# A change to a kernel

A Trainium2 kernel in raw Bass. Each change is traced through the code before it is run; then its result is given, and at the end why.

## The inputs

From the reference program:

~~~python
kernel_name = 'mk_metaformer_d1_conv_nchw384_r2_755444'
~~~

The reference program's inputs, by name, type and shape:

~~~text
x: float32 [16, 192, 32, 32]
L0_conv_weight: float32 [192, 1, 7, 7]
L0_ffn_W1: float32 [768, 192]
L0_ffn_b1: float32 [768]
L0_ffn_W2: float32 [192, 768]
L0_ffn_b2: float32 [192]
~~~

## The kernel

This version passes the check below.

~~~python
import concourse.bass as bass
from concourse import mybir
from contextlib import ExitStack
F32 = mybir.dt.float32
F16 = mybir.dt.float16
ALU = mybir.AluOpType
ACT = mybir.ActivationFunctionType
AX = mybir.AxisListType
RMAX = bass.bass_isa.ReduceOp.max
P = 128
B, C, H, W = 16, 192, 32, 32
PIX = H * W
HID = 4 * C
KS, PAD = 7, 3
GROUPS = 5
C1 = C - P
PAIRS = B // 2
CHUNKS = (2, 3, 3)
FIRST = (0, CHUNKS[0], CHUNKS[0] + CHUNKS[1])
QW = 32
HALF = PIX // 2
QTR = HALF // 2
HROWS = H // 2
TILES = B
JOBS = 2 * TILES
TW = 3 * HALF
NST = 3 * HROWS
DEV = 4
CUN = 4
UNITS = 32 // CUN
SLOT0 = (2 * CHUNKS[0] + 3, 2 * (CHUNKS[0] + CHUNKS[1]) + 3, TILES + 2 * CHUNKS[0])
SLOTF = TILES + 2 * (CHUNKS[0] + CHUNKS[1])
WITH = tuple(z - a for a, z in zip(SLOT0, SLOT0[1:] + (SLOTF,)))
PW = 3 * PIX
XSC, WSC = 16.0, 256.0
QB, QEPS = 128.0, 1e-5
CLIP = 127.99999237060547
HSC = 256.0
MT = HID // P
MH = MT // 2
RP1 = HID // GROUPS // 3
RP2 = C // GROUPS
FT = (B // GROUPS * GROUPS) * 2
GT = FT // GROUPS
LAST = FT - GT
OW = HALF + QTR
YR, Y2R = 8, 8
LAGA = GT
LAG2 = LAGA + 1
LAGE = LAG2 + 1
LAGF = LAGE + GT
LEAD = 2
RW = 64
PREP = 3 + 2 + MT
KP = 2 * KS
def build(nc, x, cw, w1, b1, w2, b2, out):
    ctx = ExitStack()
    with ctx:
        arena = ctx.enter_context(nc.sbuf_tensor("arena", [P, 51712], F32))
        def view(at, words, dt=F32):
            v = arena[:, at:at + words]
            return v if dt == F32 else v.bitcast(dt)
        def sb(name, shape, dt=F32):
            return ctx.enter_context(nc.sbuf_tensor(name, shape, dt))
        def sem(name):
            return ctx.enter_context(nc.semaphore(name))
        ker_d = nc.dram_tensor("ker_d", (C // 2, RW, 2 * KP), F16).ap()
        band_d = nc.dram_tensor("band_d", (C // 2, QW, QW * 2 * KP), F16).ap()
        wt_d = nc.dram_tensor("wt_d", (P, 2 * HID + MT * C), F16).ap()
        x1_d = nc.dram_tensor("x1_d", (B, C, PIX), F32).ap()
        tn_d = nc.dram_tensor("tn_d", (B, C, PIX), F32).ap()
        R0 = DEV * TW
        R1 = R0 + CHUNKS[0] * PW
        R3 = R1 + max(CHUNKS[:2]) * PW
        R2 = R3 + CHUNKS[2] * PW
        A2 = R2 + max(CHUNKS[1:]) * PW
        A3 = A2 + 2 * 2 * 2 * QW * 4 * KP // 2
        assert A3 + 3 * TW == 51712
        def split_pairs(at, pairs):
            return [view(at + e * pairs * PW // 2, pairs * PW // 2, F16)
                    .rearrange("p (k s h i) -> p k s h i", k=pairs, s=3, h=H) for e in range(2)]
        XC = [view(a, k * PW).rearrange("p (k s n) -> p k s n", k=k, s=3)
              for a, k in zip((R0, R1, R2), CHUNKS)]
        XN = [split_pairs(a, k) for a, k in zip((R1, R2, R3), CHUNKS)]
        BD = view(A2, A3 - A2, F16).rearrange("p (g r c j k) -> p g r c j k", g=2, r=2, c=P, j=2)
        STG = view(A3, 3 * TW).rearrange("p (r s n) -> p r s n", r=3, s=3)
        DV = view(0, DEV * TW).rearrange("p (r s n) -> p r s n", r=DEV, s=3)
        w1f = view(R3, GROUPS * 3 * C).rearrange("p (g n) -> p g n", g=GROUPS)
        at = R3 + GROUPS * 3 * C
        w1s = view(at, GROUPS * 3 * C // 2, F16).rearrange("p (g r c) -> p g r c", g=GROUPS, r=3)
        at += GROUPS * 3 * C // 2
        w2f = view(at, GROUPS * HID).rearrange("p (g n) -> p g n", g=GROUPS)
        at += GROUPS * HID
        w2s = view(at, GROUPS * HID // 2, F16).rearrange("p (g m f) -> p g m f", g=GROUPS, m=MT)
        at += GROUPS * HID // 2
        kraw = view(at, 98)[0:C // 2].rearrange("p (s a b) -> p s a b", s=2, a=KS)
        kacc = view(at + 98, 98)[0:C // 2].rearrange("p (s a b) -> p s a b", s=2, a=KS)
        kpad = view(at + 196, 896, F16)[0:C // 2].rearrange("p (t s k) -> p t s k", t=RW, s=2)
        ones = view(at + 1092, P)
        assert at + 1220 <= A2
        WTN = 2 * HID + MT * C
        at = A2
        def weights(v):
            return (v[:, 0:HID], v[:, HID:2 * HID], v[:, 2 * HID:WTN].rearrange("p (m c) -> p m c", m=MT))
        wtb = view(R3, WTN // 2, F16)
        W1P, W1Q, W2P = weights(wtb)
        TAW = view(at, 2 * HALF).rearrange("p (r n) -> p r n", r=2)
        TA = view(at, 2 * HALF, F16).rearrange("p (r n) -> p r n", r=2)
        at += 2 * HALF
        TB = view(at, 2 * (HALF + 1), F16).rearrange("p (r n) -> p r n", r=2)
        at += 2 * (HALF + 1) + 2
        HI = view(at, MT * HALF, F16).rearrange("p (r m n) -> p r m n", r=2, m=MT)
        at += MT * HALF
        WT = view(at, WTN // 2, F16)
        W1A, W1B, W2T = weights(WT)
        at += WTN // 2
        assert at <= A3
        Y = view(R0, YR * MT * HALF).rearrange("p (r m n) -> p r m n", r=YR, m=MT)
        assert R0 + YR * MT * HALF == R2
        Y2 = view(R2, Y2R * OW).rearrange("p (r n) -> p r n", r=Y2R)
        XO = view(R2 + Y2R * OW, 2 * OW).rearrange("p (r n) -> p r n", r=2)
        assert (Y2R + 2) * OW <= A2 - R2
        assert LAST % YR == 0 and GT == YR - 2 and GT * OW <= 2 * MT * HALF
        SPARE = view(R0 + GT * MT * HALF, GT * OW).rearrange("p (r n) -> p r n", r=GT)
        sumlo = sb("sumlo", [P, P])
        sumhi = sb("sumhi", [P, P])
        sumall = sb("sumall", [P, P])
        ident = sb("ident", [P, P], F16)
        b1s = sb("b1s", [P, MT])
        b2s = sb("b2s", [P, 2])
        eps = sb("eps", [P, 2])
        S1 = sb("S1", [P, 2, NST])
        S2 = sb("S2", [P, 2, NST])
        MU = sb("MU", [P, 2, NST])
        SD = sb("SD", [P, 2, NST])
        RS = sb("RS", [P, 2, NST])
        wsum = sb("wsum", [P, 2 * GROUPS])
        wmean = sb("wmean", [P, 2 * GROUPS])
        am = sb("am", [P, GT])
        am2 = sb("am2", [P, GT])
        gm = sb("gm", [P, 8])
        bank = [ctx.enter_context(nc.psum_tensor(f"bank{i}", [P, 512], F32)) for i in range(5)]
        sqp = ctx.enter_context(nc.psum_tensor("sqp", [P, TW], F32))
        cps = bank[0:4]
        stp = bank[4]
        m1p = bank[0:4]
        m2p = [[bank[4][:, :], sqp[:, 0:512]], [sqp[:, 512:1024], sqp[:, 1024:1536]]]
        t1a = bank[0][:, 0:480].bitcast(F16)
        t1b = bank[1][:, 0:480].bitcast(F16)
        t2 = [bank[2 + m // 3][:, (m % 3) * 96:(m % 3) * 96 + 95].bitcast(F16).rearrange("p (g q) -> p g q", g=GROUPS)
              for m in range(MT)]
        ld_w = sem("ld_w"); ld_k = sem("ld_k"); ld_b = sem("ld_b")
        ld_x = [sem(f"ld_x{i}") for i in range(3)]
        ld_band = [sem(f"ld_band{r}") for r in range(2)]
        st_ker = sem("st_ker"); st_band = sem("st_band"); st_wt = sem("st_wt"); ld_wt = sem("ld_wt")
        st_x1 = sem("st_x1"); st_tn = sem("st_tn")
        consts = sem("consts"); zeroed = sem("zeroed")
        ker_step = sem("ker_step"); bias_step = sem("bias_step")
        prep_sum = sem("prep_sum"); prep_tot = sem("prep_tot"); prep_mean = sem("prep_mean")
        prep_sign = sem("prep_sign"); prep_t = sem("prep_t"); prep_done = sem("prep_done")
        ln = {n: sem(f"ln_{n}") for n in "s1 mps mu d sq s2 vps sd r xn hi lo".split()}
        xb = sem("xb")
        xadd = sem("xadd")
        xt = sem("xt")
        tt = sem("tt")
        conv = sem("conv")
        free = [sem(f"free{i}") for i in range(4)]
        ld_ta = [sem(f"ld_ta{i}") for i in range(2)]
        ld_xo = [sem(f"ld_xo{i}") for i in range(2)]
        ld_xl = sem("ld_xl")
        st_o = [sem(f"st_o{i}") for i in range(2)]
        st_tail = sem("st_tail")
        mm1 = sem("mm1"); ev1 = sem("ev1"); mm2 = [sem("mm2a"), sem("mm2b")]; ev2 = sem("ev2")
        amx = sem("amx"); amx2 = sem("amx2")
        gmx = sem("gmx"); gall = sem("gall"); gsc_t = sem("gsc_t"); gsc = sem("gsc")
        gmx2 = sem("gmx2"); gall2 = sem("gall2"); gsc2_t = sem("gsc2_t"); gsc2 = sem("gsc2")
        gelu = sem("gelu"); hs = sem("hs"); hi2 = sem("hi2"); lo2 = sem("lo2"); lo2v = sem("lo2v")
        clipd = sem("clipd"); fin = sem("fin")
        block = ctx.enter_context(nc.Block())
        def xslab(t, dram):
            k, cols = t // 2, slice((t % 2) * HALF, (t % 2 + 1) * HALF)
            return (dram[2 * k:2 * k + 2, 0:P, cols].rearrange("b c n -> c b n"),
                    dram[2 * k, P:C, cols], dram[2 * k + 1, P:C, cols])
        def load_x(eng, t, slot):
            a, lo, hi = xslab(t, x)
            eng.dma_start(STG[:, slot, 0:2, :], a).then_inc(ld_x[slot], 16)
            eng.dma_start(STG[0:C1, slot, 2, :], lo).then_inc(ld_x[slot], 16)
            eng.dma_start(STG[C1:P, slot, 2, :], hi).then_inc(ld_x[slot], 16)
        def store_tile(eng, t, dst, slot, done):
            a, lo, hi = xslab(t, dst)
            eng.dma_start(a, STG[:, slot, 0:2, :]).then_inc(done, 16)
            eng.dma_start(lo, STG[0:C1, slot, 2, :]).then_inc(done, 16)
            eng.dma_start(hi, STG[C1:P, slot, 2, :]).then_inc(done, 16)
        def chunk_of(t):
            c = max(c for c in range(3) if t // 2 >= FIRST[c])
            return c, t // 2 - FIRST[c]
        def xtile(t):
            c, k = chunk_of(t)
            return XC[c][:, k, :, (t % 2) * HALF:(t % 2 + 1) * HALF]
        def dev(n):
            return DV[:, n % DEV]
        def source(n):
            return dev(n) if 2 * CHUNKS[0] <= n < TILES else xtile(n % TILES)
        def brings(n):
            return n >= TILES + 2 * CHUNKS[0]
        def brought(n):
            return n + 1 if n < TILES else n + 1 - 2 * CHUNKS[0]
        def slot_free(eng, n):
            if n >= DEV:
                eng.wait_ge(ln["lo"], n - DEV + 1)
        def slot(n, stages, channel=None, after=()):
            for i, (stage, lag) in enumerate(stages):
                if 0 <= n - lag < JOBS:
                    stage(n - lag)
                for j in range(CUN):
                    if channel and after[j] == i:
                        channel(j)
        def part(n, e):
            if n < TILES:
                (c, k), h0 = chunk_of(n), (n % 2) * HROWS
                return XN[c][e][:, k, :, h0:h0 + HROWS, :]
            return xtile(n - TILES).bitcast(F16).rearrange("p s (h i e) -> p s h i e", i=QW, e=2)[:, :, :, :, e]
        def rows(v):
            return v.rearrange("p s (h i) -> p s h i", i=QW)
        def per_row(v, par):
            return v[:, par, :].rearrange("p (s h) -> p s h", s=3).unsqueeze(3).to_broadcast([P, 3, HROWS, QW])
        def channel(v, i):
            return v[:, :, :, :, i:i + 1] if isinstance(i, int) else v[:, :, :, :, bass.ds(i, 1)]
        def conv_words(g, chunk, i):
            ns, pairs = 2 - g, CHUNKS[chunk]
            at = 2 * g * pairs * H
            v = XC[chunk][:, :, 2 * g:2 * g + ns, :].rearrange("p k s (h i) -> p k s h i", i=QW)
            return channel(v, i).rearrange("p k s h o -> p k (s h o)"), \
                cps[i % CUN][:, at:at + pairs * ns * H].rearrange("p (k n) -> p k n", k=pairs)
        def low_half(u):
            return Y[:, u % YR, :, :].bitcast(F16).rearrange("p m (n e) -> p m n e", e=2)[:, :, :, 0]
        def low_parts(u):
            if u < LAST:
                return (slice(0, MH), slice(MH, MT)), None
            return (slice(0, 2), slice(2, 4)), slice(4, MT)
        def result(u):
            if u < LAST:
                return XO[:, u % 2, :]
            return SPARE[:, u - LAST, :]
        def halves(dram, b, cols):
            return [dram[b, P:C, cols.start + e * QTR:cols.start + (e + 1) * QTR] for e in range(2)]
        def next_x(eng, n):
            if brings(n + 1) and n + 1 < JOBS:
                eng.wait_ge(xb, brought(n))
                load_x(eng, n + 1 - TILES, 2)
        def results(eng, n):
            if TILES <= n < JOBS:
                eng.wait_ge(xt, n - TILES + 1)
                store_tile(eng, n - TILES, x1_d, 0, st_x1)
            if TILES <= n - 4 < JOBS:
                eng.wait_ge(tt, n - TILES - 3)
                store_tile(eng, n - TILES - 4, tn_d, 1, st_tn)
        @block.sync
        def _(sp):
            sp.dma_start(kraw, cw.rearrange("(p s) o a b -> p (s o) a b", s=2)).then_inc(ld_k, 16)
            for t in range(3):
                load_x(sp, t, t)
            sp.wait_ge(ker_step, 12)
            sp.dma_start(ker_d, kpad.rearrange("p t s k -> p t (s k)")).then_inc(st_ker, 16)
            for g in range(GROUPS):
                sp.dma_start(w1f[0:RP1, g, :], w1[g * 3 * RP1:(g + 1) * 3 * RP1, :]
                             .rearrange("(p r) c -> p (r c)", r=3)).then_inc(ld_w, 16)
                sp.dma_start(w2f[0:RP2, g, :], w2[g * RP2:(g + 1) * RP2, :]).then_inc(ld_w, 16)
            sp.wait_ge(st_ker, 16)
            for n in range(4):
                m0, mn, step = n * (C // 8), C // 8, 2 * KP
                src = bass.AP(ker_d.tensor, (m0 * RW + QW - 1) * step, [[RW * step, mn], [-step, QW], [1, QW * step]])
                sp.dma_start(band_d[m0:m0 + mn, :, :], src).then_inc(st_band, 16)
            sp.dma_start(b1s[:, :], b1.rearrange("(m p) -> p m", p=P), allow_slow_non_contiguous=True).then_inc(ld_b, 16)
            sp.dma_start(b2s[:, 0:1], b2[0:P].rearrange("(p o) -> p o", o=1)).then_inc(ld_b, 16)
            for e in range(2):
                sp.dma_start(b2s[e * C1:(e + 1) * C1, 1:2], b2[P:C].rearrange("(p o) -> p o", o=1)).then_inc(ld_b, 16)
            for t in range(3, SLOT0[0] + 2):
                sp.wait_ge(xb, t - 2)
                load_x(sp, t, t % 3)
            sp.wait_ge(st_band, 64)
            sp.wait_ge(zeroed, 1)
            def load_bands(pair, r, done):
                if done is not None:
                    sp.wait_ge(conv, done)
                for q in range(4):
                    quads = band_d.rearrange("(q m) w n -> q m w n", q=C // QW)[q::4 + q % 2 - q]
                    at = slice(pair, pair + 1) if isinstance(pair, int) else bass.ds(pair, 1)
                    src = quads[0:2, at, :, :].rearrange("g o w n -> w (g o) n")
                    dst = BD[q * QW:(q + 1) * QW, :, r, q * QW:(q + 1) * QW, :, :].rearrange("p g c j k -> p g (c j k)")
                    sp.dma_start(dst, src).then_inc(ld_band[r], 16)
            for r in range(2):
                load_bands(r, r, None)
            for chunk in range(3):
                with sp.Fori(1 if chunk == 0 else 0, UNITS) as m:
                    for r in range(2):
                        load_bands(2 * m + r, r, 4 * m + 2 * r - 2 + 32 * chunk)
            def load_tokens(s):
                b, half, cols = s // 2, s % 2, slice((s % 2) * HALF, (s % 2 + 1) * HALF)
                sp.wait_ge(st_tn, 48 * (b // 2 * 2 + half + 1))
                if s >= 2:
                    sp.wait_ge(mm1, MT * (s - 1))
                sp.dma_start(TAW[:, s % 2, :], tn_d[b, 0:P, cols]).then_inc(ld_ta[s % 2], 16)
                src = tn_d[b, P:C, cols].bitcast(F16)
                sp.dma_start(TB[0:C1, s % 2, 1:1 + 2 * HALF], src).then_inc(ld_ta[s % 2], 16)
                sp.dma_start(TB[C1:P, s % 2, 0:2 * HALF], src).then_inc(ld_ta[s % 2], 16)
            def load_x1(u):
                b, half, cols = u // 2, u % 2, slice((u % 2) * HALF, (u % 2 + 1) * HALF)
                here = ld_xo[u % 2] if u < LAST else ld_xl
                sp.wait_ge(st_x1, 48 * (b // 2 * 2 + half + 1))
                if 2 <= u < LAST:
                    sp.wait_ge(st_o[u % 2], 48 * (u // 2))
                sp.dma_start(result(u)[:, 0:HALF], x1_d[b, 0:P, cols]).then_inc(here, 16)
                for e, src in enumerate(halves(x1_d, b, cols)):
                    sp.dma_start(result(u)[e * C1:(e + 1) * C1, HALF:OW], src).then_inc(here, 16)
            def store(u):
                b, cols = u // 2, slice((u % 2) * HALF, (u % 2 + 1) * HALF)
                sp.wait_ge(fin, u + 1)
                sp.dma_start(out[b, 0:P, cols], result(u)[:, 0:HALF]).then_inc(st_o[u % 2], 16)
                for e, dst in enumerate(halves(out, b, cols)):
                    sp.dma_start(dst, result(u)[e * C1:(e + 1) * C1, HALF:OW]).then_inc(st_o[u % 2], 16)
            sp.wait_ge(conv, 3 * QW)
            sp.wait_ge(st_wt, 16)
            sp.dma_start(WT, wt_d[:, :]).then_inc(ld_wt, 16)
            for s in range(-LEAD, FT + LAGF + 1):
                n = SLOTF + LEAD + s
                next_x(sp, n)
                results(sp, n)
                if 0 <= s + 2 < FT:
                    load_tokens(s + 2)
                if 0 <= s - LAGF - 1 < FT:
                    store(s - LAGF - 1)
                if s == LAST + LAG2 + 1:
                    sp.wait_ge(mm2[1], LAST)
                    for u in range(LAST, FT):
                        load_x1(u)
                if 0 <= s - LAGF + 1 < LAST:
                    if s - LAGF + 1 == 0:
                        sp.wait_ge(tt, TILES)
                    load_x1(s - LAGF + 1)
                if s == LAGF:
                    sp.wait_ge(st_x1, 48 * TILES)
                    sp.dma_start(out[B - 1, :, :], x1_d[B - 1, :, :]).then_inc(st_tail, 16)
            sp.wait_ge(st_tail, 16)
            for e in range(2):
                sp.wait_ge(st_o[e], 48 * (FT // 2))
            sp.wait_ge(st_tn, 48 * TILES)
        @block.gpsimd
        def _(pool):
            pool.memset(ident[:, :], 0.0).then_inc(consts, 1)
            pool.memset(sumlo[:, :], 0.0).then_inc(consts, 1)
            pool.memset(sumhi[:, :], 0.0).then_inc(consts, 1)
            pool.memset(sumall[:, :], 0.0).then_inc(consts, 1)
            pool.memset(ones, 1.0).then_inc(consts, 1)
            pool.memset(eps[:, 0:1], 1e-6 / (XSC * XSC)).then_inc(consts, 1)
            pool.memset(eps[:, 1:2], 1e-5 / (XSC * XSC)).then_inc(consts, 1)
            n = 7
            pool.wait_ge(consts, n)
            pool.affine_select(out=ident[:, :], in_=ident[:, :], compare_op=ALU.not_equal, fill=1.0, base=0,
                               pattern=[[-1, P]], channel_multiplier=1).then_inc(consts, 1)
            n += 1
            for q in range(4):
                for m in (sumall, sumlo if q < 2 else sumhi):
                    v = m[:, :].rearrange("p (a b) -> p a b", b=QW)
                    pool.affine_select(out=v, in_=v, compare_op=ALU.not_equal, fill=1.0, base=-q * QW,
                                       pattern=[[0, 4], [-1, QW]], channel_multiplier=1).then_inc(consts, 1)
                    n += 1
                    pool.wait_ge(consts, n)
            pool.memset(view(A2, A3 - A2), 0.0).then_inc(zeroed, 1)
            def centre(n):
                pool.wait_ge(ln["mu"], n + 1)
                slot_free(pool, n)
                pool.tensor_tensor(out=rows(dev(n)), in0=rows(source(n)), in1=per_row(MU, n % 2),
                                   op=ALU.subtract).then_inc(ln["d"], 1)
            def scale(n):
                pool.wait_ge(ln["r"], n + 1)
                v = rows(dev(n))
                pool.tensor_tensor(out=v, in0=v, in1=per_row(RS, n % 2), op=ALU.mult).then_inc(ln["xn"], 1)
            def low(n):
                if n >= TILES:
                    pool.wait_ge(ln["hi"], n + 1)
                    pool.tensor_tensor(out=part(n, 1), in0=rows(dev(n)), in1=part(n, 0),
                                       op=ALU.subtract).then_inc(ln["lo"], 1)
            stages = ((low, 3), (scale, 2), (centre, 0))
            for n in range(SLOTF):
                slot(n, stages)
            for s in range(-LEAD, FT + LAGF):
                slot(SLOTF + LEAD + s, stages)
                if 1 <= s <= FT and s % GT == 0:
                    g = s // GT - 1
                    pool.wait_ge(gmx, g + 1)
                    pool.partition_all_reduce(gm[:, 1:2], gm[:, 0:1], P, RMAX).then_inc(gall, 1)
                u = s - LAGA
                if 0 <= u < FT:
                    for e, ms in enumerate(low_parts(u)[0]):
                        pool.wait_ge(hi2, 2 * u + 1 + (ms.stop > MH))
                        pool.tensor_tensor(out=low_half(u)[:, ms, :], in0=Y[:, u % YR, ms, :],
                                           in1=HI[:, u % 2, ms, :], op=ALU.subtract).then_inc(lo2, 1)
                u = s - LAGE
                if 0 <= u < FT and u % GT == GT - 1:
                    pool.wait_ge(gmx2, u // GT + 1)
                    pool.partition_all_reduce(gm[:, 5:6], gm[:, 4:5], P, RMAX).then_inc(gall2, 1)
        @block.scalar
        def _(act):
            def stat(dst, src, func, bias=None, **kw):
                def go(o, i, lo, hi):
                    b = {} if bias is None else {"bias": bias[lo:hi, :]}
                    return act.activation(o, i, func, **b, **kw)
                go(dst[:, 0:2 * HROWS], src[:, 0:2 * HROWS], 0, P)
                go(dst[0:C1, 2 * HROWS:NST], src[0:C1, 0:HROWS], 0, C1)
                return go(dst[C1:P, 2 * HROWS:NST], src[C1:P, HROWS:2 * HROWS], C1, P)
            def mean(n):
                act.wait_ge(ln["mps"], n + 1)
                stat(MU[:, n % 2, :], stp[:, (n % 2) * 32:(n % 2) * 32 + 32], ACT.Copy, scale=1.0 / C) \
                    .then_inc(ln["mu"], 1)
            def deviation(n):
                act.wait_ge(ln["vps"], n + 1)
                p = n // TILES
                stat(SD[:, n % 2, :], stp[:, 64 + (n % 2) * 32:96 + (n % 2) * 32], ACT.Sqrt,
                     bias=eps[:, p:p + 1], scale=1.0 / (C * XSC * XSC)).then_inc(ln["sd"], 1)
            def square(n):
                act.wait_ge(ln["d"], n + 1)
                if n >= 1:
                    act.wait_ge(ln["s2"], n)
                act.activation(sqp[:, :].rearrange("p (s n) -> p s n", s=3), dev(n), ACT.Square) \
                    .then_inc(ln["sq"], 1)
            def high(n):
                act.wait_ge(ln["xn"], n + 1)
                if n == 2 * CHUNKS[0]:
                    act.wait_ge(prep_done, PREP)
                if n == 2 * (CHUNKS[0] + CHUNKS[1]):
                    act.wait_ge(st_wt, 16)
                if n >= TILES:
                    act.wait_ge(xt, n - TILES + 1)
                act.activation(part(n, 0), rows(dev(n)), ACT.Copy).then_inc(ln["hi"], 1)
            stages = ((deviation, 2), (high, 3), (square, 1), (mean, 0))
            def signs(g):
                act.activation(w1s[0:RP1, g, :, :], w1f[0:RP1, g, :].rearrange("p (r c) -> p r c", r=3), ACT.Sign,
                               bias=wmean[0:RP1, g:g + 1], scale=1.0).then_inc(prep_sign, 1)
                act.activation(w2s[0:RP2, g, :, :], w2f[0:RP2, g, :].rearrange("p (m f) -> p m f", m=MT), ACT.Sign,
                               bias=wmean[0:RP2, GROUPS + g:GROUPS + g + 1], scale=1.0).then_inc(prep_sign, 1)
            for n in range(SLOT0[0]):
                slot(n, stages)
                if n == 3:
                    act.wait_ge(prep_mean, 2)
                if 3 <= n < 6:
                    for g in range(2 * n - 6, min(2 * n - 4, GROUPS)):
                        signs(g)
            act.wait_ge(prep_done, PREP)
            act.dma_start(wt_d[:, :], wtb).then_inc(st_wt, 16)
            def fetch(n):
                if n + 2 < TILES:
                    act.wait_ge(xb, n)
                    load_x(act, n + 2, (n + 2) % 3)
                next_x(act, n)
            def keep(n):
                results(act, n)
            def evac(chunk, i):
                act.wait_ge(conv, QW * chunk + i + 1)
                for g in range(2):
                    dst, src = conv_words(g, chunk, i)
                    act.activation(dst, src, ACT.Copy, scale=1.0 / (XSC * WSC)).then_inc(free[i % CUN], 1)
            stages = ((deviation, 2), (high, 3), (square, 1), (fetch, 0), (mean, 0), (keep, 0))
            for n in range(SLOT0[0], SLOT0[1]):
                slot(n, stages)
            for chunk in (1, 2):
                for m in range(UNITS):
                    if m < WITH[chunk]:
                        slot(SLOT0[chunk] + m, stages, lambda j: evac(chunk, CUN * m + j), (0, 2, 4, 5))
                    else:
                        for j in range(CUN):
                            evac(chunk, CUN * m + j)
            def hidden(s):
                for m in range(MT):
                    c = s * MT + m
                    act.wait_ge(mm1, c + 1)
                    if m == 0 and s == 0:
                        act.wait_ge(tt, 2 * CHUNKS[0])
                    if m == 0 and s == CHUNKS[0]:
                        act.wait_ge(tt, SLOTF - TILES)
                    if m == 0 and s >= YR:
                        act.wait_ge(mm2[1], s - YR + 1)
                    act.activation(Y[:, s % YR, m, :], m1p[c % 4][:, :], ACT.Identity, bias=b1s[:, m:m + 1],
                                   scale=1.0).then_inc(ev1, 1)
            def gelus(u):
                act.wait_ge(gsc, u // GT + 1)
                act.activation(Y[:, u % YR, :, :], Y[:, u % YR, :, :], ACT.Gelu, scale=gm[:, 3:4]).then_inc(gelu, 1)
            def highs(u):
                for e in range(2):
                    ms = slice(e * MH, (e + 1) * MH)
                    act.wait_ge(hs, 2 * u + e + 1)
                    if u >= 2:
                        act.wait_ge(mm2[1], u - 1)
                    act.activation(HI[:, u % 2, ms, :], Y[:, u % YR, ms, :], ACT.Copy).then_inc(hi2, 1)
            stages = ((deviation, 2), (high, 3), (square, 1), (mean, 0))
            for s in range(-LEAD, FT + LAGF):
                slot(SLOTF + LEAD + s, stages)
                u = s - LAGA
                if 0 <= s < FT and (u < 0 or u % GT == 0):
                    hidden(s)
                if 0 <= u < FT - GT or u == FT - GT:
                    gelus(u)
                if 0 <= s < FT and not (u < 0 or u % GT == 0):
                    hidden(s)
                if FT - GT <= u < FT - 1:
                    gelus(u + 1)
                if 0 <= u < FT:
                    highs(u)
        @block.vector
        def _(dve):
            v = nc.vector
            v.memset(kpad, 0.0).then_inc(ker_step, 1)
            dve.wait_ge(ld_k, 16)
            rev = slice(None, None, -1)
            def rot(s, k):
                w = kraw[:, s, :, :]
                if k == 1:
                    return w[:, :, rev].rearrange("p a b -> p b a")
                if k == 2:
                    return w[:, rev, rev]
                return w[:, rev, :].rearrange("p a b -> p b a")
            n = 1
            for k in (1, 2, 3):
                for s in range(2):
                    v.tensor_tensor(out=kacc[:, s, :, :], in0=(kraw if k == 1 else kacc)[:, s, :, :], in1=rot(s, k),
                                    op=ALU.add).then_inc(ker_step, 1)
                n += 2
                dve.wait_ge(ker_step, n)
            v.tensor_scalar(kacc, kacc, 0.25 * WSC, None, ALU.mult).then_inc(ker_step, 1)
            dve.wait_ge(ker_step, 8)
            kr = kpad.rearrange("p t s (a e) -> p s t a e", e=2)
            t0 = QW - PAD - 1
            ends = [(kacc[:, s, :, :].rearrange("p a b -> p b a")[:, rev, :],
                     kr[:, s, t0:t0 + KS, :, 0], kr[:, s, t0:t0 + KS, :, 1]) for s in range(2)]
            for src, high, low in ends:
                v.tensor_copy(high, src).then_inc(ker_step, 1)
            dve.wait_ge(ker_step, 10)
            for src, high, low in ends:
                v.tensor_tensor(out=low, in0=src, in1=high, op=ALU.subtract).then_inc(ker_step, 1)
            def weight_sums():
                dve.wait_ge(ld_w, 160)
                v.memset(wsum[:, :], 0.0).then_inc(bias_step, 1)
                dve.wait_ge(bias_step, 1)
                v.reduce_sum(wsum[0:RP1, 0:GROUPS], w1f[0:RP1, :, :], axis=AX.X).then_inc(prep_sum, 1)
                v.reduce_sum(wsum[0:RP2, GROUPS:], w2f[0:RP2, :, :], axis=AX.X).then_inc(prep_sum, 1)
            def weight_means():
                dve.wait_ge(prep_tot, 1)
                v.tensor_scalar(wmean[:, 0:GROUPS], bank[0][:, 0:GROUPS], -1.0 / (3 * RP1 * C), None, ALU.mult) \
                    .then_inc(prep_mean, 1)
                v.tensor_scalar(wmean[:, GROUPS:], bank[0][:, GROUPS:2 * GROUPS], -1.0 / (RP2 * HID), None, ALU.mult) \
                    .then_inc(prep_mean, 1)
                dve.wait_ge(ld_b, 64)
                v.tensor_scalar(b1s[:, :], b1s[:, :], XSC, None, ALU.mult).then_inc(bias_step, 1)
                v.tensor_scalar(b2s[:, :], b2s[:, :], HSC, None, ALU.mult).then_inc(bias_step, 1)
                dve.wait_ge(bias_step, 3)
            def weight_copies():
                dve.wait_ge(prep_t, 1)
                v.memset(W1P[:, GROUPS * 3 * RP1:], 0.0).then_inc(prep_done, 1)
                v.memset(W1Q[:, GROUPS * 3 * RP1:], 0.0).then_inc(prep_done, 1)
                v.memset(W2P[:, :, GROUPS * RP2:], 0.0).then_inc(prep_done, 1)
                for dst, src in ((W1P, t1a), (W1Q, t1b)):
                    o = dst[:, 0:GROUPS * 3 * RP1].rearrange("p (g q r) -> p g r q", g=GROUPS, r=3)
                    i = src.rearrange("p (g r q) -> p g r q", g=GROUPS, r=3)[:, :, :, 0:RP1]
                    v.tensor_copy(o, i).then_inc(prep_done, 1)
                dve.wait_ge(prep_t, 2)
                for m in range(MT):
                    v.tensor_copy(W2P[:, m, 0:GROUPS * RP2].rearrange("p (g q) -> p g q", g=GROUPS),
                                  t2[m]).then_inc(prep_done, 1)
            def bring(n):
                if n < TILES:
                    dve.wait_ge(ld_x[n % 3], 48 * (n // 3 + 1))
                    if n >= 2 * CHUNKS[0]:
                        slot_free(dve, n)
                    v.transpose(source(n), STG[:, n % 3, :, :]).then_inc(xb, 1)
                    dve.wait_ge(xb, n + 1)
                elif brings(n):
                    added = n - TILES - 2 * CHUNKS[0] + 1
                    dve.wait_ge(ld_x[2], 48 * (TILES // 3 + added))
                    slot_free(dve, n)
                    v.transpose(dev(n), STG[:, 2, :, :]).then_inc(xb, 1)
                    dve.wait_ge(xb, brought(n))
                    if n in SLOT0 or n == SLOTF:
                        for f in free:
                            dve.wait_ge(f, 2 * UNITS * (chunk_of(n - TILES)[0] + 1))
                    x1 = xtile(n - TILES)
                    v.tensor_tensor(out=x1, in0=x1, in1=dev(n), op=ALU.add).then_inc(xadd, 1)
                    dve.wait_ge(xadd, added)
            def red1(n):
                if n == TILES:
                    for f in free:
                        dve.wait_ge(f, 2 * UNITS)
                v.reduce_sum(S1[:, n % 2, :].rearrange("p (s h) -> p s h", s=3), rows(source(n)), axis=AX.X) \
                    .then_inc(ln["s1"], 1)
                if n >= TILES:
                    if n > TILES:
                        dve.wait_ge(st_x1, 48 * (n - TILES))
                    v.transpose(STG[:, 0, :, :], xtile(n - TILES)).then_inc(xt, 1)
            def red2(n):
                dve.wait_ge(ln["sq"], n + 1)
                v.reduce_sum(S2[:, n % 2, :], sqp[:, :].rearrange("p (a i) -> p a i", i=QW), axis=AX.X) \
                    .then_inc(ln["s2"], 1)
            def recip(n):
                dve.wait_ge(ln["sd"], n + 1)
                v.reciprocal(RS[:, n % 2, :], SD[:, n % 2, :]).then_inc(ln["r"], 1)
            def low(n):
                if n < TILES:
                    dve.wait_ge(ln["hi"], n + 1)
                    v.tensor_tensor(out=part(n, 1), in0=rows(dev(n)), in1=part(n, 0),
                                    op=ALU.subtract).then_inc(ln["lo"], 1)
            def back(n):
                if n >= TILES:
                    dve.wait_ge(ln["lo"], n + 1)
                    if n > TILES:
                        dve.wait_ge(st_tn, 48 * (n - TILES))
                    v.transpose(STG[:, 1, :, :], xtile(n - TILES)).then_inc(tt, 1)
            stages = ((bring, 0), (red1, 0), (back, 4), (low, 3), (recip, 2), (red2, 1))
            def add_conv(i):
                dve.wait_ge(conv, i + 1)
                for g in range(2):
                    xs, ps = conv_words(g, 0, i)
                    v.scalar_tensor_tensor(out=xs, in0=ps, scalar=1.0 / (XSC * WSC), in1=xs, op0=ALU.mult,
                                           op1=ALU.add).then_inc(free[i % CUN], 1)
            for n in range(SLOT0[0]):
                slot(n, stages)
                if n == 1:
                    weight_sums()
                if n == 2:
                    weight_means()
            weight_copies()
            for m in range(UNITS):
                if m < WITH[0]:
                    slot(SLOT0[0] + m, stages, lambda j: add_conv(CUN * m + j), (0, 1, 3, 4))
                else:
                    for j in range(CUN):
                        add_conv(CUN * m + j)
            for n in range(SLOT0[1], SLOTF):
                slot(n, stages)
            def vector_low(u):
                ms = low_parts(u)[1]
                dve.wait_ge(hi2, 2 * u + 2)
                v.tensor_tensor(out=low_half(u)[:, ms, :], in0=Y[:, u % YR, ms, :], in1=HI[:, u % 2, ms, :],
                                op=ALU.subtract).then_inc(lo2v, 1)
            for s in range(-LEAD, FT + LAGF):
                slot(SLOTF + LEAD + s, stages)
                if 1 <= s <= FT:
                    u = s - 1
                    dve.wait_ge(ev1, MT * (u + 1))
                    v.tensor_reduce(am[:, u % GT:u % GT + 1], Y[:, u % YR, :, :], AX.XY, ALU.max,
                                    apply_absolute_value=True).then_inc(amx, 1)
                    if u % GT == GT - 1:
                        g = u // GT + 1
                        dve.wait_ge(amx, s)
                        v.tensor_reduce(gm[:, 0:1], am[:, :], AX.X, ALU.max).then_inc(gmx, 1)
                        dve.wait_ge(gall, g)
                        v.tensor_scalar(gm[:, 2:3], gm[:, 1:2], 1.0 / XSC, QEPS, ALU.mult, ALU.add).then_inc(gsc_t, 1)
                        dve.wait_ge(gsc_t, 2 * g - 1)
                        v.reciprocal(gm[:, 2:3], gm[:, 2:3]).then_inc(gsc_t, 1)
                        dve.wait_ge(gsc_t, 2 * g)
                        if g >= 2:
                            dve.wait_ge(gelu, GT * (g - 1))
                        v.tensor_scalar(gm[:, 3:4], gm[:, 2:3], QB / XSC, None, ALU.mult).then_inc(gsc, 1)
                u = s - LAGA
                if 0 <= u < FT:
                    for e in range(2):
                        ms = slice(e * MH, (e + 1) * MH)
                        dve.wait_ge(gelu, u + 1)
                        v.tensor_scalar(Y[:, u % YR, ms, :], Y[:, u % YR, ms, :], HSC, HSC * CLIP, ALU.mult, ALU.min) \
                            .then_inc(hs, 1)
                u = s - LAGF
                if 0 <= u < FT and u % GT == 0:
                    g = u // GT + 1
                    dve.wait_ge(gall2, g)
                    v.tensor_scalar(gm[:, 6:7], gm[:, 5:6], 1.0 / HSC, QEPS, ALU.mult, ALU.add) \
                        .then_inc(gsc2_t, 1)
                    dve.wait_ge(gsc2_t, 2 * g - 1)
                    v.reciprocal(gm[:, 6:7], gm[:, 6:7]).then_inc(gsc2_t, 1)
                    dve.wait_ge(gsc2_t, 2 * g)
                    v.tensor_scalar(gm[:, 7:8], gm[:, 6:7], QB / HSC, None, ALU.mult).then_inc(gsc2, 1)
                if 0 <= u < FT:
                    dve.wait_ge(gsc2, u // GT + 1)
                    v.tensor_scalar(Y2[:, u % Y2R, :], Y2[:, u % Y2R, :], gm[:, 7:8], CLIP, ALU.mult, ALU.min) \
                        .then_inc(clipd, 1)
                    if u < LAST:
                        dve.wait_ge(ld_xo[u % 2], 48 * (u // 2 + 1))
                    else:
                        dve.wait_ge(ld_xl, 48 * GT)
                    dve.wait_ge(clipd, u + 1)
                    v.scalar_tensor_tensor(out=result(u), in0=Y2[:, u % Y2R, :], scalar=-CLIP,
                                           in1=result(u), op0=ALU.max, op1=ALU.add).then_inc(fin, 1)
                u = s - LAGE
                if 0 <= u < FT:
                    if u == 0:
                        dve.wait_ge(tt, TILES)
                    if u >= Y2R:
                        dve.wait_ge(fin, u - Y2R + 1)
                    for e, cols in ((0, slice(0, HALF)), (1, slice(HALF, OW))):
                        dve.wait_ge(mm2[e], u + 1)
                        v.tensor_scalar(Y2[:, u % Y2R, cols], m2p[e][u % 2][:, 0:cols.stop - cols.start],
                                        b2s[:, e:e + 1], None, ALU.add).then_inc(ev2, 1)
                    dve.wait_ge(ev2, 2 * (u + 1))
                    v.tensor_reduce(am2[:, u % GT:u % GT + 1], Y2[:, u % Y2R, :], AX.X, ALU.max,
                                    apply_absolute_value=True).then_inc(amx2, 1)
                    if u % GT == GT - 1:
                        dve.wait_ge(amx2, u + 1)
                        v.tensor_reduce(gm[:, 4:5], am2[:, :], AX.X, ALU.max).then_inc(gmx2, 1)
                if LAST <= s - LAGA < FT:
                    vector_low(s - LAGA)
        @block.tensor
        def _(pe):
            t = nc.tensor
            def channel_sums(out0, s):
                for img, edge in ((0, sumlo), (1, sumhi)):
                    o = stp[:, out0 + img * HROWS:out0 + (img + 1) * HROWS]
                    t.matmul(o, sumall[:, :], s[:, img * HROWS:(img + 1) * HROWS], start=True, stop=False)
                    last = t.matmul(o, edge[:, :], s[:, 2 * HROWS:NST], start=False, stop=True)
                return last
            def sums1(n, par):
                pe.wait_ge(ln["s1"], n + 1)
                channel_sums(par * 32, S1[:, par, :]).then_inc(ln["mps"], 1)
            def sums2(n, par):
                pe.wait_ge(ln["s2"], n + 1)
                channel_sums(64 + par * 32, S2[:, par, :]).then_inc(ln["vps"], 1)
            def stage2(n):
                if n + 1 < JOBS:
                    pe.wait_ge(ln["mu"], n + 2)
                else:
                    pe.wait_ge(ln["sd"], n)
                sums2(n, n % 2)
            def stage1(n):
                if n >= 2:
                    pe.wait_ge(ln["sd"], n - 1)
                elif n == 1:
                    pe.wait_ge(ln["mu"], 1)
                sums1(n, n % 2)
            stages = ((stage2, 2), (stage1, 0))
            def conv_channel(chunk, m, j4, first):
                j, r, i, pairs = j4 % 2, j4 // 2, CUN * m + j4, CHUNKS[chunk]
                if not first:
                    pe.wait_ge(free[j4], 2 * m + 2 * UNITS * chunk)
                pe.wait_ge(ld_band[r], 64 * m + 64 * (UNITS * chunk + 1))
                for g in range(2):
                    ns, at = 2 - g, 2 * g * pairs * H
                    ps = cps[j4][:, at:at + pairs * ns * H].rearrange("p (k s h) -> p k s h", k=pairs, s=ns)
                    order = [PAD] + [a for a in range(KS) if a != PAD]
                    for kh in order:
                        dh = kh - PAD
                        lo, hi = max(0, -dh), min(H, H - dh)
                        for wpart, xpart in ((0, 0), (0, 1), (1, 0)):
                            mv = channel(XN[chunk][xpart][:, :, 2 * g:2 * g + ns, lo + dh:hi + dh, :], i)
                            last = t.matmul(ps[:, :, :, lo:hi], BD[:, g, r, :, j, 2 * kh + wpart],
                                            mv.rearrange("p k s h o -> p k s (h o)"),
                                            start=(kh == PAD and wpart == xpart == 0),
                                            stop=(kh == order[-1] and wpart == 1))
                last.then_inc(conv, 1)
            def unit(chunk, m, parity=None, first=False):
                for j4 in range(CUN):
                    conv_channel(chunk, m, j4, first)
                    if parity is None:
                        continue
                    if j4 == 0:
                        pe.wait_ge(ln["mu"], m + SLOT0[chunk])
                        sums2(m + (SLOT0[chunk] - 2), parity)
                    if j4 == 1:
                        pe.wait_ge(ln["sd"], m + (SLOT0[chunk] - 1))
                        sums1(m + SLOT0[chunk], parity)
            pe.wait_ge(consts, 16)
            for n in range(SLOT0[0]):
                slot(n, stages)
                if n == 2:
                    pe.wait_ge(prep_sum, 2)
                    t.matmul(bank[0][:, 0:2 * GROUPS], ones, wsum[:, :], start=True, stop=True).then_inc(prep_tot, 1)
            pe.wait_ge(prep_sign, 2 * GROUPS)
            for g in range(GROUPS):
                for r in range(3):
                    c = (3 * g + r) * 64
                    t.transpose(t1a[:, c:c + RP1], w1s[0:RP1, g, r, 0:P], ident[0:RP1, 0:RP1])
                    t.transpose(t1b[:, c:c + RP1], w1s[0:RP1, g, r, C1:C], ident[0:RP1, 0:RP1])
                    last = t.transpose(t1b[0:C1, c:c + RP1], w1s[0:RP1, g, r, P:C], ident[0:RP1, 0:RP1])
            last.then_inc(prep_t, 1)
            for m in range(MT):
                for g in range(GROUPS):
                    last = t.transpose(t2[m][:, g, :], w2s[0:RP2, g, m, :], ident[0:RP2, 0:RP2])
            last.then_inc(prep_t, 1)
            pe.wait_ge(prep_done, PREP)
            for chunk in range(3):
                pe.wait_ge(ln["lo"], 2 * (FIRST[chunk] + CHUNKS[chunk]))
                par, have, m0 = SLOT0[chunk] % 2, WITH[chunk], 0
                if chunk == 0:
                    unit(0, 0, par, first=True)
                    m0 = 1
                with pe.Fori(m0, m0 + (have - m0) // 2) as h:
                    for e in range(2):
                        unit(chunk, 2 * h + (e - m0), (par + m0 + e) % 2)
                if (have - m0) % 2:
                    unit(chunk, have - 1, (par + have - 1) % 2)
                with pe.Fori(have, UNITS) as m:
                    unit(chunk, m)
            for f in free:
                pe.wait_ge(f, 3 * 2 * UNITS)
            for s in range(-LEAD, FT + LAG2):
                slot(SLOTF + LEAD + s, stages)
                if s == 0:
                    pe.wait_ge(ld_wt, 16)
                if 0 <= s < FT:
                    pe.wait_ge(ld_ta[s % 2], 48 * (s // 2 + 1))
                    ta = TA[:, s % 2, :].rearrange("p (n e) -> p n e", e=2)
                    tb = TB[:, s % 2, 1:1 + 2 * HALF].rearrange("p (n e) -> p n e", e=2)
                    for m in range(MT):
                        c = s * MT + m
                        if c >= 4:
                            pe.wait_ge(ev1, c - 3)
                        o = m1p[c % 4][:, :]
                        fs = slice(m * P, (m + 1) * P)
                        t.matmul(o, W1A[:, fs], ta[:, :, 0], start=True, stop=False)
                        t.matmul(o, W1A[:, fs], ta[:, :, 1], start=False, stop=False)
                        t.matmul(o, W1B[:, fs], tb[:, :, 0], start=False, stop=True).then_inc(mm1, 1)
                u = s - LAG2
                if 0 <= u < FT:
                    if u == 0:
                        pe.wait_ge(ln["sd"], JOBS)
                    if u >= 2:
                        pe.wait_ge(ev2, 2 * (u - 1))
                    ours, vectors = low_parts(u)
                    for m in range(MT):
                        for e, ms in enumerate(ours):
                            if m == ms.start:
                                pe.wait_ge(lo2, 2 * u + e + 1)
                        if vectors and m == vectors.start:
                            pe.wait_ge(lo2v, u - LAST + 1)
                        for n, src in enumerate((HI[:, u % 2, m, :], low_half(u)[:, m, :])):
                            last = t.matmul(m2p[0][u % 2], W2T[:, m, 0:P], src, start=(m == n == 0),
                                            stop=(m == MT - 1 and n == 1))
                    last.then_inc(mm2[0], 1)
                    for m in range(MT):
                        for n, src in enumerate((HI[:, u % 2, m, :], low_half(u)[:, m, :])):
                            for e in range(2):
                                last = t.matmul(m2p[1][u % 2][e * C1:(e + 1) * C1, 0:QTR], W2T[:, m, P:C],
                                                src[:, e * QTR:(e + 1) * QTR], start=(m == n == 0),
                                                stop=(m == MT - 1 and n == 1))
                    last.then_inc(mm2[1], 1)
def kernel(x, L0_conv_weight, L0_ffn_W1, L0_ffn_b1, L0_ffn_W2, L0_ffn_b2):
    import numpy as np
    import concourse.bacc as bacc
    from concourse.bass_utils import run_bass_kernel_spmd
    nc = bacc.Bacc("TRN2", target_bir_lowering=False, num_devices=1)
    arrays, args = {}, []
    for name, a in (("x", np.asarray(x).reshape(B, C, PIX)), ("cw", L0_conv_weight), ("w1", L0_ffn_W1),
                    ("b1", L0_ffn_b1), ("w2", L0_ffn_W2), ("b2", L0_ffn_b2)):
        a = np.ascontiguousarray(a)
        arrays[name] = a
        args.append(nc.dram_tensor(name, a.shape, mybir.dt.from_np(a.dtype), kind="ExternalInput").ap())
    out = nc.dram_tensor("out", (B, C, PIX), F32, kind="ExternalOutput").ap()
    build(nc, *args, out)
    r = run_bass_kernel_spmd(nc, [arrays], core_ids=[0])
    return r.results[0]["out"].reshape(B, C, H, W)
~~~

## The check

Each version is built for the chip and then run in the instruction-level simulator with its race detector on. The run must end, and the outputs must be finite and agree with the reference within bounds. A version can fail by a data race, a semaphore race, a deadlock, NaN or inf, wrong values, a read of memory that it has not written, or a refusal by the build. The simulator fills memory that was never written with NaN and refuses most reads of bytes that still belong to an earlier tile.

## Change 1, to the kernel above

~~~diff
--- before.py
+++ after.py
@@ -205,6 +205,8 @@
             return n >= TILES + 2 * CHUNKS[0]
         def brought(n):
             return n + 1 if n < TILES else n + 1 - 2 * CHUNKS[0]
+        def added(n):
+            return n - TILES - 2 * CHUNKS[0] + 1
         def slot_free(eng, n):
             if n >= DEV:
                 eng.wait_ge(ln["lo"], n - DEV + 1)
@@ -245,9 +247,9 @@
         def halves(dram, b, cols):
             return [dram[b, P:C, cols.start + e * QTR:cols.start + (e + 1) * QTR] for e in range(2)]
         def next_x(eng, n):
-            if brings(n + 1) and n + 1 < JOBS:
-                eng.wait_ge(xb, brought(n))
-                load_x(eng, n + 1 - TILES, 2)
+            if brings(n + 2) and n + 2 < JOBS:
+                eng.wait_ge(xb, brought(n + 1))
+                load_x(eng, n + 2 - TILES, 2)
         def results(eng, n):
             if TILES <= n < JOBS:
                 eng.wait_ge(xt, n - TILES + 1)
@@ -275,7 +277,7 @@
             sp.dma_start(b2s[:, 0:1], b2[0:P].rearrange("(p o) -> p o", o=1)).then_inc(ld_b, 16)
             for e in range(2):
                 sp.dma_start(b2s[e * C1:(e + 1) * C1, 1:2], b2[P:C].rearrange("(p o) -> p o", o=1)).then_inc(ld_b, 16)
-            for t in range(3, SLOT0[0] + 2):
+            for t in range(3, SLOT0[0] + 3):
                 sp.wait_ge(xb, t - 2)
                 load_x(sp, t, t % 3)
             sp.wait_ge(st_band, 64)
@@ -381,7 +383,15 @@
                     pool.wait_ge(ln["hi"], n + 1)
                     pool.tensor_tensor(out=part(n, 1), in0=rows(dev(n)), in1=part(n, 0),
                                        op=ALU.subtract).then_inc(ln["lo"], 1)
-            stages = ((low, 3), (scale, 2), (centre, 0))
+            def add(n):
+                if brings(n):
+                    pool.wait_ge(xb, brought(n))
+                    if n in SLOT0 or n == SLOTF:
+                        for f in free:
+                            pool.wait_ge(f, 2 * UNITS * (chunk_of(n - TILES)[0] + 1))
+                    x1 = xtile(n - TILES)
+                    pool.tensor_tensor(out=x1, in0=x1, in1=dev(n), op=ALU.add).then_inc(xadd, 1)
+            stages = ((low, 3), (centre, 0), (scale, 2), (add, -1))
             for n in range(SLOTF):
                 slot(n, stages)
             for s in range(-LEAD, FT + LAGF):
@@ -449,9 +459,9 @@
             act.wait_ge(prep_done, PREP)
             act.dma_start(wt_d[:, :], wtb).then_inc(st_wt, 16)
             def fetch(n):
-                if n + 2 < TILES:
-                    act.wait_ge(xb, n)
-                    load_x(act, n + 2, (n + 2) % 3)
+                if n + 3 < TILES:
+                    act.wait_ge(xb, n + 1)
+                    load_x(act, n + 3, n % 3)
                 next_x(act, n)
             def keep(n):
                 results(act, n)
@@ -572,21 +582,16 @@
                     if n >= 2 * CHUNKS[0]:
                         slot_free(dve, n)
                     v.transpose(source(n), STG[:, n % 3, :, :]).then_inc(xb, 1)
+                elif brings(n):
+                    dve.wait_ge(ld_x[2], 48 * (TILES // 3 + added(n)))
+                    slot_free(dve, n)
+                    v.transpose(dev(n), STG[:, 2, :, :]).then_inc(xb, 1)
+            def red1(n):
+                if n < TILES:
                     dve.wait_ge(xb, n + 1)
                 elif brings(n):
-                    added = n - TILES - 2 * CHUNKS[0] + 1
-                    dve.wait_ge(ld_x[2], 48 * (TILES // 3 + added))
-                    slot_free(dve, n)
-                    v.transpose(dev(n), STG[:, 2, :, :]).then_inc(xb, 1)
-                    dve.wait_ge(xb, brought(n))
-                    if n in SLOT0 or n == SLOTF:
-                        for f in free:
-                            dve.wait_ge(f, 2 * UNITS * (chunk_of(n - TILES)[0] + 1))
-                    x1 = xtile(n - TILES)
-                    v.tensor_tensor(out=x1, in0=x1, in1=dev(n), op=ALU.add).then_inc(xadd, 1)
-                    dve.wait_ge(xadd, added)
-            def red1(n):
-                if n == TILES:
+                    dve.wait_ge(xadd, added(n))
+                elif n == TILES:
                     for f in free:
                         dve.wait_ge(f, 2 * UNITS)
                 v.reduce_sum(S1[:, n % 2, :].rearrange("p (s h) -> p s h", s=3), rows(source(n)), axis=AX.X) \
@@ -613,13 +618,14 @@
                     if n > TILES:
                         dve.wait_ge(st_tn, 48 * (n - TILES))
                     v.transpose(STG[:, 1, :, :], xtile(n - TILES)).then_inc(tt, 1)
-            stages = ((bring, 0), (red1, 0), (back, 4), (low, 3), (recip, 2), (red2, 1))
+            stages = ((red1, 0), (bring, -1), (back, 4), (low, 3), (recip, 2), (red2, 1))
             def add_conv(i):
                 dve.wait_ge(conv, i + 1)
                 for g in range(2):
                     xs, ps = conv_words(g, 0, i)
                     v.scalar_tensor_tensor(out=xs, in0=ps, scalar=1.0 / (XSC * WSC), in1=xs, op0=ALU.mult,
                                            op1=ALU.add).then_inc(free[i % CUN], 1)
+            bring(0)
             for n in range(SLOT0[0]):
                 slot(n, stages)
                 if n == 1:
@@ -627,12 +633,17 @@
                 if n == 2:
                     weight_means()
             weight_copies()
+            def add_lagging(c):
+                if 0 <= c - 2:
+                    add_conv(c - 2)
             for m in range(UNITS):
                 if m < WITH[0]:
-                    slot(SLOT0[0] + m, stages, lambda j: add_conv(CUN * m + j), (0, 1, 3, 4))
+                    slot(SLOT0[0] + m, stages, lambda j: add_lagging(CUN * m + j), (0, 1, 3, 4))
                 else:
                     for j in range(CUN):
-                        add_conv(CUN * m + j)
+                        add_lagging(CUN * m + j)
+            for i in range(QW - 2, QW):
+                add_conv(i)
             for n in range(SLOT0[1], SLOTF):
                 slot(n, stages)
             def vector_low(u):
~~~

### Trace

**Step 1. The diff, hunk by hunk.**
- `added(n)` moves to the shared helpers. It only computes a count.
- `next_x` loads job n+2 into `STG` slot 2 on `ld_x[2]`, after `xb >= brought(n + 1)`.
- The sync preload range becomes 3 to 9, touching `STG` slots and `ld_x`.
- Pool gains a stage `add` at lag -1, which takes over the residual add (`xtile`, `dev`, `free`, `xb`, `xadd`). `centre` moves ahead of `scale`.
- ACT `fetch` loads tile n+3 into slot n%3 after `xb >= n + 1`.
- In DVE `bring` loses its `xb` wait, its `free` waits and the add. `red1` gains waits on `xb` or `xadd`.
- The DVE stage order becomes `((red1, 0), (bring, -1), (back, 4), (low, 3), (recip, 2), (red2, 1))`, with `bring(0)` called before the loop.
- `add_conv` runs two channels late, and the last two channels are added after the unit loop.

**Step 2. Constants.** `CHUNKS = (2, 3, 3)` gives `SLOT0 = (7, 13, 20)`, `SLOTF = 26`, `WITH = (6, 7, 6)`. Also `TILES = 16`, `JOBS = 32`, `DEV = 4`. `brings(n)` is true from n = 20. `brought(19) = 16` and `brought(20) = 17`.

**Step 3. `next_x`.** The first trip is n = 18: wait `xb >= 16`, then load tile 4 into slot 2. Does slot 2 still hold unread data? Its last tile was 14, read by the transpose that takes `xb` to 15, so 16 covers it. At n = 19 the wait is 17, after the transpose for job 20. ACT reaches n = 25 (job 27), sync takes n = 26 to 29 (jobs 28 to 31). Each load is issued once. The count at `bring(20)` is 48 * (5 + 1) = 288: five earlier tiles plus this one. It agrees.

**Step 4. Preload and `fetch`.** Sync loads tiles 3 to 9. Tile 9 waits for `xb >= 7`, the read of tile 6 from the same slot 0. ACT's `fetch(7)` waits for 8 and loads tile 10 into slot 1, after tile 7 was read. The last is `fetch(12)`: tile 15, slot 0, `xb >= 13`, after tile 12. There is no gap or double load, and each `ld_x` wait is met before the next load on that semaphore is issued.

**Step 5. DVE slots 0 to 2.** `slot` calls `stage(n - lag)`, so lag -1 means `bring(n + 1)`.
- Before the loop: `bring(0)`.
- Slot 0: `red1(0)` waits `xb >= 1`, then `bring(1)`.
- Slot 1: `red1(1)`, `bring(2)`, `red2(0)`, then `weight_sums`.
- Slot 2: `red1(2)`, `bring(3)`, `recip(0)`, `red2(1)`, then `weight_means`.

Jobs 0 to 3 are below `2 * CHUNKS[0] = 4`, so `bring` calls no `slot_free` for them, and `source` is `xtile`. Can slot 2 finish? `recip(0)` needs `sd` 1. That comes from ACT `deviation(0)` after PE `sums2(0)`. PE waits for `mu >= 2`, which ACT's `mean(1)` supplies in its slot 1. `weight_means` needs `prep_tot`, issued by PE after its slot 2, whose `sums1(2)` needs `s1` 3 (already issued on DVE) and `sd` 1. So slot 3 is reached.

**Step 6. DVE slot 3.** The order is `red1(3)`, `bring(4)`, nothing for `back(-1)`, `low(0)`, `recip(1)`, `red2(2)`. `bring(4)` takes the branch `if n < TILES`, waits `ld_x[1] >= 96`, then meets `if n >= 2 * CHUNKS[0]: slot_free(dve, n)`. With n = 4, `slot_free` passes `n >= DEV` and emits `eng.wait_ge(ln["lo"], n - DEV + 1)`, that is `lo >= 1`.

Who gives the first `lo`? DVE's own `low(0)` does, with `.then_inc(ln["lo"], 1)` under `if n < TILES`. It is the next emitted stage, after `bring(4)` on the same queue. The Trainium skill's PSUM page says the VectorE queue is strict FIFO, so `low(0)` cannot pass the wait in front of it.

**Step 7. Could another engine supply it?** Pool's `low` also increments `ln["lo"]`, but only under `if n >= TILES`, and its stage for job 16 is slot 19. Pool cannot go there: `centre(4)` calls `slot_free(pool, 4)`, which also needs `lo >= 1`. No other line increments `ln["lo"]`. The value stays 0.

The previous order put `bring(n)` in slot n, needing `low(n - 4)`, which slot n - 1 had already issued. Moving `bring` one slot earlier makes it need `low(n - 3)`, which belongs to the same slot and now stands behind it. The wait is a true one: `dev(4)` and `dev(0)` are the same quarter of `DV`.

**Step 8. What the others do.** PE, ACT and Pool run until they need later DVE results. ACT's `high(0)` can finish after `scale(0)`, but it increments `hi`, not `lo`. PE's conv for chunk 0 needs `lo >= 4`. Sync stalls in its preload at `xb >= 5`. No engine can release DVE.

**Step 9. Pool's new stages.** `add(20)` is called at slot 19 and waits for `xb >= 17`, then `free` at 16 * (1 + 1) = 32, since `chunk_of(4)` is chunk 1. Operands are both SBUF F32 in `arena`, legal on GpSimd. `add` reads `dev(n)` before `centre(n)` overwrites it on the same engine, and waits hold that order: `centre(n)` waits for `mu`, which follows from `red1(n)`, and `red1(n)` waits for the `xadd` of `add(n)`. `red1(20)` waits `xadd >= 1`, so the sum is complete before it is read. `centre` before `scale` leaves `scale(n - 2)` gated by `r`; nothing in the first slots makes `mu(n)` depend on that same `scale`.

**Step 10. Lagging `add_conv`.** Inside units c - 2 runs from 0 to 29, and the tail adds 30 and 31. Each `free` still receives 16 increments in chunk 0. PE at channel i waits for channel i - 4, while DVE may hold back two, so the lag alone does not close a loop.

**Step 11. Weighing.** The memory accesses before slot 3 remain ordered: `red1` waits on `xb`, loads wait on the transposes, and no new operand is illegal. The first fault is the DVE wait on `lo >= 1` placed before the only instruction that can raise it. It holds on every schedule, and comes long before the new Pool add runs. The forecast is a hang at DVE slot 3.

Verdict before the run: it deadlocks (chance of passing: 2 in 100).

### Result

The version deadlocked.

~~~text
DeadlockException: Deadlock detected!
simulate(): machine quiescent with 31 timeline(s) still parked — deadlock:
  core 0 I-100: parked on SemWait { wait: SyncWait { sync_type: semaphore, id: 136, ant_name: Some("xb"), wait_mode: sem_ge_imm, wait_value: Some(5), wait_reg: None }, receive_overhead_ns: 0 }
  core 0 I-1245: parked on SemWait { wait: SyncWait { sync_type: semaphore, id: 130, ant_name: Some("ln_vps"), wait_mode: sem_ge_imm, wait_value: Some(3), wait_reg: None }, receive_overhead_ns: 8 }
  core 0 I-2639: parked on SemWait { wait: SyncWait { sync_type: semaphore, id: 135, ant_name: Some("ln_lo"), wait_mode: sem_ge_imm, wait_value: Some(1), wait_reg: None }, receive_overhead_ns: 7 }
[cut]
~~~

## Trying a fix

Steps 6 and 7 found this: I-2639 is parked on ln_lo >= 1 and I-100 on xb >= 5, which only bring(4) can supply. The repair must issue low(n - 3) before bring(n + 1), retaining the DV slot guard and early bring.

~~~diff
--- before.py
+++ after.py
@@ -619,5 +619,5 @@
                         dve.wait_ge(st_tn, 48 * (n - TILES))
                     v.transpose(STG[:, 1, :, :], xtile(n - TILES)).then_inc(tt, 1)
-            stages = ((red1, 0), (bring, -1), (back, 4), (low, 3), (recip, 2), (red2, 1))
+            stages = ((red1, 0), (back, 4), (low, 3), (bring, -1), (recip, 2), (red2, 1))
             def add_conv(i):
                 dve.wait_ge(conv, i + 1)
~~~

In slot 3, low(0) now precedes bring(4); later, Pool's low(16) releases bring(20), and ACT's high(16) stands ahead of the fetch that waits for xb 17. The lagged conv adds keep PE supplied, and add(20) waits for chunk 1, which needs no later Pool work. The remaining risk is a hidden race or cycle after job 20, where the add crosses to Pool; the traced orderings leave that risk small. Chance of passing: 88 in 100.

The patched version passed the check.

The pass confirms that issuing `low` ahead of `bring` removes the deadlock, though the patched version was not run on a chip. The patch cures the fault: the guard on `DV` stays and `bring` still runs one slot early. It gives up the place of `bring` ahead of `back` and `low`; from `bring(4)` on, the guard lets no transpose run before the `low` that frees its part of `DV`. Placing `bring` last in the same tuple would also put it behind `low`; no run tested that.

## Why change 1 failed

A wait in an in-order queue can be met only by an instruction ahead of it or by another engine. Strict FIFO for VectorE, from the Trainium skill's PSUM page, joined with the emission order of `slot`, decides the case. Before the change, each `bring(n)` that calls `slot_free` needed `low(n - 4)`, issued one slot earlier.

A chip would hang too, since the wait sits in the program and no instruction that can still run raises that semaphore.

The trace in hindsight. The forecast before the first run was right. Step 6 decided it, with step 7 excluding other sources of `lo`; both hold.

Step 7's stop at `centre(4)` is real, but Pool halts sooner, at `scale(1)`, which needs `r` 2 from `recip(1)` behind `bring(4)`; the printed part of the message does not show that wait.

The result bears out steps 5 and 8: slot 3 is reached, and sync stalls in its preload. The failing run never reached the new Pool add or the lagged `add_conv` of steps 9 and 10; both stand in the patched version, which passed.

To carry over. When a stage is moved earlier in a software pipeline, recompute which trip's release its buffer wait needs, and check that the releasing instruction is emitted ahead of that wait if both sit on the same in-order queue, or, if it sits on another queue, that it needs nothing from behind the wait.
